# A change to a kernel

A Trainium2 kernel in Tile for eight cores. Each change is traced through the code before it is run; then its result is given, and at the end why.

## The inputs

From the reference program:

~~~python
kernel_name = 'mk_xattn_ffn_d2_seqx_r8_9ba844'
~~~

The reference program's inputs, by name, type and shape, before any split over the cores:

~~~text
x: bfloat16 [16, 128, 128]
ctx_768: bfloat16 [16, 128, 96]
L0_xattn_Wq: bfloat16 [128, 128]
L0_xattn_bq: bfloat16 [128]
L0_xattn_Wk: bfloat16 [96, 128]
L0_xattn_bk: bfloat16 [128]
L0_xattn_Wv: bfloat16 [96, 128]
L0_xattn_bv: bfloat16 [128]
L0_ffn_Wg: bfloat16 [128, 8]
L0_ffn_W1: bfloat16 [8, 128, 256]
L0_ffn_W2: bfloat16 [8, 256, 128]
L1_xattn_Wq: bfloat16 [128, 1024]
L1_xattn_Wk: bfloat16 [96, 1024]
L1_xattn_Wv: bfloat16 [96, 1024]
L1_xattn_Wo: bfloat16 [1024, 128]
L1_xattn_bo: bfloat16 [128]
L1_ffn_gate_wi: bfloat16 [128, 512]
L1_ffn_gate_bi: bfloat16 [512]
L1_ffn_gate_wo: bfloat16 [512, 128]
L1_ffn_gate_bo: bfloat16 [128]
L1_ffn_exp_wi: bfloat16 [8, 128, 512]
L1_ffn_exp_bi: bfloat16 [8, 512]
L1_ffn_exp_wo: bfloat16 [8, 512, 128]
L1_ffn_exp_bo: bfloat16 [8, 128]
~~~

## The kernel

This version passes the check below.

~~~python
import math
import concourse.bass as bass
from concourse import mybir
from concourse.masks import make_identity
ACT = mybir.ActivationFunctionType
ALU = mybir.AluOpType
AX = mybir.AxisListType
F32 = mybir.dt.float32
BF = mybir.dt.bfloat16
FH = mybir.dt.float16
LAM = 1.0507009873554804934193349852946
ALPHA = 1.6732632423543772848170429916717
EPS = 1e-5
ALL8 = ("core_a", "core_b", "hbm")
CAP = 32
OFF = 1000.0
def input_shard_spec():
    return {"x": (ALL8, None, None), "ctx_768": (ALL8, None, None)}
class Planner:
    LOOK = 0.5
    LAT = {"PE": 200, "DVE": 165, "ACT": 175, "POOL": 180, "DMA": 0}
    def __init__(self, banks):
        self.ops, self.writers, self.readers = [], {}, {}
        self.banks = banks
        self.bonus = 0
    def src(self, key, t):
        self.ops.append(dict(alts=[("DMA", t)], fn=None, deps=set(), ps=[], bonus=0))
        self.writers[key] = [len(self.ops) - 1]
    def op(self, alts, fn, w=(), r=(), acc=False):
        i = len(self.ops)
        deps = set()
        ps = [k for k in list(w) + list(r) if isinstance(k, Lazy)]
        for k in r:
            deps.update(self.writers[k])
            self.readers.setdefault(k, []).append(i)
        for k in w:
            if k in self.writers and not acc:
                deps.update(self.writers[k])
            deps.update(self.readers.get(k, ()))
            self.writers.setdefault(k, []).append(i)
        deps.discard(i)
        self.ops.append(dict(alts=alts, fn=fn, deps=deps, ps=ps, bonus=self.bonus))
    def plan(self):
        ops = self.ops
        n = len(ops)
        succ = [[] for _ in ops]
        for i, o in enumerate(ops):
            for d in o["deps"]:
                succ[d].append(i)
        rank = [0.0] * n
        for i in range(n - 1, -1, -1):
            o = ops[i]
            e, d = min(o["alts"], key=lambda a: a[1])
            rank[i] = (0 if e == "DMA" else d) + max((rank[j] + self.LAT[e] for j in succ[i]), default=0)
        rank = [r + o["bonus"] for r, o in zip(rank, ops)]
        last = {}
        for i, o in enumerate(ops):
            for p in o["ps"]:
                last.setdefault(p, set()).add(i)
        done = [None] * n
        eng_of = [None] * n
        free = {"PE": 0.0, "DVE": 0.0, "ACT": 0.0, "POOL": 0.0}
        live, bankfree = {}, [0.0] * self.banks
        order = []
        pending = []
        for i, o in enumerate(ops):
            if o["alts"][0][0] == "DMA":
                done[i] = o["alts"][0][1]
                eng_of[i] = "DMA"
            else:
                pending.append(i)
        while pending:
            cands = []
            for i in pending:
                o = ops[i]
                if any(done[d] is None for d in o["deps"]):
                    continue
                new = [p for p in o["ps"] if p not in live]
                t_bank = 0.0
                if new:
                    fr = sorted(bankfree)
                    if len(fr) < len(new):
                        continue
                    t_bank = fr[len(new) - 1] + (150 if fr[len(new) - 1] else 0)
                opts = []
                for e, d in o["alts"]:
                    t = max([free[e], t_bank] + [done[x] + (0 if eng_of[x] == e == "PE" else
                                                           125 if eng_of[x] == e else self.LAT[eng_of[x]])
                                                 for x in o["deps"]])
                    opts.append((t + d, t, -rank[i], i, e, d, new))
                opts.sort()
                cands.append(opts[0][1:])
            assert cands, "no schedule: psum banks"
            t0, _, _, e0, d0, _ = min(cands, key=lambda c: (c[0], c[1]))
            best = min((c for c in cands if c[3] == e0 and c[0] <= t0 + self.LOOK * d0), key=lambda c: (c[1], c[0]))
            t, _, i, e, d, new = best
            pending.remove(i)
            done[i] = t + d
            eng_of[i] = e
            free[e] = t + d + (4 if e == "PE" else 0)
            for p in new:
                bankfree.sort()
                bankfree.pop(0)
                live[p] = True
            for p in ops[i]["ps"]:
                last[p].discard(i)
                if not last[p]:
                    bankfree.append(done[i])
            order.append((t, i, e))
        self.end = max(d for d in done)
        order.sort()
        return order
class Lazy:
    def __init__(self, make):
        self.make, self.tile = make, None
    def __getitem__(self, k):
        if self.tile is None:
            self.tile = self.make()
        return self.tile[k]
def kernel(tc, ins, outs):
    nc = tc.nc
    out = outs[0]
    with (
        tc.sbuf_pool(name="w", bufs=1) as wp,
        tc.sbuf_pool(name="s", bufs=3) as sp,
        tc.psum_pool(name="ps", bufs=8) as pp,
    ):
        cnt = [0]
        def T(shape, dt=BF, name=None):
            cnt[0] += 1
            return wp.tile(shape, dt, name=(name or "t") + str(cnt[0]))
        def S(shape, dt=FH, tag="s"):
            return sp.tile(shape, dt, name=tag, tag=tag)
        def P(shape, dt=F32):
            return pp.tile(shape, dt, name="ps", tag="ps")
        mm = nc.tensor.matmul
        V = nc.vector
        A = nc.scalar
        G_ = nc.gpsimd
        A.preload_act_table_set("natural_log_exp_and_others")
        def load(shape, key, view=None, eng=None, sub=None):
            t = T(shape)
            (eng or nc.sync).dma_start(out=t[:] if sub is None else t[sub], in_=view if view is not None else ins[key][:, :])
            return t
        ctx = load([128, 2, 96], None, ins["ctx_768"].rearrange("b s d -> s b d"))
        x = load([128, 2, 128], None, ins["x"].rearrange("b s d -> s b d"))
        Wk0 = T([97, 128])
        nc.sync.dma_start(out=Wk0[0:96, :], in_=ins["L0_xattn_Wk"][:, :])
        nc.sync.dma_start(out=Wk0[96:97, :], in_=ins["L0_xattn_bk"][:].unsqueeze(0))
        Wq0 = load([128, 128], "L0_xattn_Wq")
        bq0 = load([128, 1], None, ins["L0_xattn_bq"][:].unsqueeze(1))
        Wv0 = T([97, 128])
        nc.sync.dma_start(out=Wv0[0:96, :], in_=ins["L0_xattn_Wv"][:, :])
        nc.sync.dma_start(out=Wv0[96:97, :], in_=ins["L0_xattn_bv"][:].unsqueeze(0))
        Wk1 = load([96, 1024], "L1_xattn_Wk")
        Wq1 = load([128, 1024], "L1_xattn_Wq")
        Wg = load([128, 8], "L0_ffn_Wg")
        W1 = load([128, 8, 256], None, ins["L0_ffn_W1"].rearrange("e d f -> d e f"))
        W2 = load([128, 8, 2, 128], None, ins["L0_ffn_W2"].rearrange("e (p c) d -> p e c d", c=2))
        Wv1 = load([96, 1024], "L1_xattn_Wv")
        Wo1 = load([128, 8, 128], None, ins["L1_xattn_Wo"].rearrange("(c p) d -> p c d", p=128))
        gwi = load([128, 512], "L1_ffn_gate_wi")
        gwo = load([128, 4, 128], None, ins["L1_ffn_gate_wo"].rearrange("(p c) d -> p c d", c=4))
        ewi = load([128, 8, 512], None, ins["L1_ffn_exp_wi"].rearrange("e d f -> d e f"))
        ewo = load([128, 8, 4, 128], None, ins["L1_ffn_exp_wo"].rearrange("e (p c) d -> p e c d", c=4))
        identb = T([128, 128])
        make_identity(nc, identb[:])
        ident = T([128, 128], FH)
        V.tensor_copy(out=ident[:], in_=identb[:])
        epsb = T([128, 1], F32)
        V.memset(epsb[:], EPS)
        lna = T([128, 1], F32)
        V.memset(lna[:], math.log(ALPHA))
        ones = T([128, 128], FH)
        V.memset(ones[:], 1.0)
        gboP = T([128, 128], FH)
        V.memset(gboP[:], 0.0)
        gboR = T([1, 128])
        G_.dma_start(out=gboR[:], in_=ins["L1_ffn_gate_bo"][:].unsqueeze(0))
        gbiP = T([128, 512])
        V.memset(gbiP[:], 0.0)
        G_.dma_start(out=gbiP[0:1, :], in_=ins["L1_ffn_gate_bi"][:].unsqueeze(0))
        ebiP = T([128, 512])
        V.memset(ebiP[:], 0.0)
        G_.dma_start(out=ebiP[0:8, :], in_=ins["L1_ffn_exp_bi"][:, :])
        eboP = T([128, 128])
        V.memset(eboP[:], 0.0)
        G_.dma_start(out=eboP[0:8, :], in_=ins["L1_ffn_exp_bo"][:, :])
        bo1B = T([128, 128])
        G_.dma_start(out=bo1B[:], in_=ins["L1_xattn_bo"][:].unsqueeze(0).to_broadcast([128, 128]))
        v1 = T([128, 2, 16, 65], FH)
        V.memset(v1[:, :, :, 64], 1.0)
        selE = T([128, 8, CAP])
        G_.memset(selE[:], 1.0)
        G_.affine_select(out=selE[:], in_=selE[:], compare_op=ALU.is_equal, fill=0.0,
                         base=0, pattern=[[-1, 8], [0, CAP]], channel_multiplier=1)
        tri = T([128, 128], FH)
        G_.memset(tri[:], 1.0)
        G_.affine_select(out=tri[:], in_=tri[:], compare_op=ALU.is_gt, fill=0.0,
                         base=0, pattern=[[1, 128]], channel_multiplier=-1)
        iot = T([128, CAP], mybir.dt.int32)
        G_.iota(iot[:], pattern=[[1, CAP]], base=-int(OFF), channel_multiplier=0)
        iotf = T([128, CAP], FH)
        G_.tensor_copy(out=iotf[:], in_=iot[:])
        perm = T([128, 2, 2, 128], FH)
        G_.memset(perm[:], 1.0)
        G_.affine_select(out=perm[:], in_=perm[:], compare_op=ALU.is_equal, fill=0.0,
                         base=0, pattern=[[128, 2], [-1, 2], [-2, 128]], channel_multiplier=1)
        G_.tensor_scalar(out=gboP[0:1, :], in0=gboR[:], scalar1=1.0 / LAM, scalar2=None, op0=ALU.mult)
        pl_ = Planner(8)
        op = pl_.op
        E = {"DVE": V, "ACT": A}
        for k, t in (("ctx", 2500), ("x", 2900), ("Wk0", 3400), ("Wq0", 3900), ("bq0", 4250), ("Wv0", 4950), ("Wk1", 5900),
                     ("Wq1", 6700), ("Wg", 7000), ("W1", 8700), ("W2", 10300), ("Wv1", 10900), ("Wo1", 12400),
                     ("gwi", 12700), ("gwo", 13100), ("ewi", 16300), ("ewo", 19500)):
            pl_.src(k, t)
        def PS(shape, dt=F32):
            return Lazy(lambda: P(shape, dt))
        def pe(cols, w, r, fn, acc=False, extra=0):
            op([("PE", sum(max(27, c * 0.83) for c in cols) + extra)], fn, w, r, acc)
        def dve(d, w, r, fn):
            op([("DVE", d)], lambda e: fn(), w, r)
        def act(d, w, r, fn):
            op([("ACT", d)], lambda e: fn(), w, r)
        def pool(d, w, r, fn):
            op([("POOL", d)], lambda e: fn(), w, r)
        def copy(e, out_, in_, scale=None):
            if e == "ACT":
                if scale is None:
                    A.copy(out_, in_)
                else:
                    A.mul(out_, in_, scale)
            elif scale is None:
                V.tensor_copy(out=out_, in_=in_)
            else:
                V.tensor_scalar(out=out_, in0=in_, scalar1=scale, scalar2=None, op0=ALU.mult)
        def evac(n, w, r, fn, half=False, only=None):
            alts = [("ACT", n * 0.836 + 50), ("DVE", n / (1.92 if half else 0.96) + 65)]
            if only:
                alts = [a for a in alts if a[0] == only]
            op(alts, fn, w, r)
        def stats(tag, xin, xk):
            mv, st = T([128, 2], F32), T([128, 6], F32)
            dve(202, [tag + "st"], [xk], lambda: V.bn_stats(out=st[:], in_=xin))
            dve(75, [tag + "mv"], [tag + "st"], lambda: V.bn_aggr(out=mv[:], in_=st[:]))
            lv, rs = T([128, 1], F32), T([128, 1], F32)
            act(188, [tag + "lv"], [tag + "mv"], lambda: A.activation(lv[:], mv[:, 1:2], ACT.Ln, bias=epsb[:], scale=1.0))
            act(94, [tag + "rs"], [tag + "lv"], lambda: A.activation(rs[:], lv[:], ACT.Exp, scale=-0.5))
            return mv, rs
        def layernorm(tag, xin, xk, xn):
            mv, rs = stats(tag, xin, xk)
            dve(256, [tag + "xn"], [tag + "mv", tag + "rs", xk], lambda: V.tensor_scalar(
                out=xn[:], in0=xin, scalar1=mv[:, 0:1], scalar2=rs[:], op0=ALU.subtract, op1=ALU.mult))
        def transposed(tag, src, sk, dst, dk):
            pT = PS([128, 128], FH)
            pe([128], [pT], [sk], lambda e: nc.tensor.transpose(pT[:], src[:], ident[:]))
            evac(128, [dk], [pT], lambda e: copy(e, dst, pT[:]), half=True, only="DVE")
        ctxT = T([97, 2, 128])
        V.memset(ctxT[96:97, :, :], 1.0)
        cT = ctxT[:].rearrange("p b k -> p (b k)")
        cT96 = ctxT[0:96, :, :].rearrange("p b k -> p (b k)")
        pc = PS([96, 2, 128], BF)
        def f(e):
            for b in range(2):
                nc.tensor.transpose(pc[:, b, :], ctx[:, b, :], identb[:])
        pe([128, 128], [pc], ["ctx"], f)
        dve(198, ["ctxT"], [pc], lambda: V.tensor_copy(out=ctxT[0:96, :, :], in_=pc[:]))
        pw, Wq0T = PS([128, 128], BF), T([128, 128])
        pe([128], [pw], ["Wq0"], lambda e: nc.tensor.transpose(pw[:], Wq0[:], identb[:]))
        evac(128, ["Wq0T"], [pw], lambda e: copy(e, Wq0T[:], pw[:]), half=True)
        pk, k0 = PS([128, 256]), T([128, 256], FH)
        pe([256], [pk], ["Wk0", "ctxT"], lambda e: mm(pk[:], lhsT=Wk0[:], rhs=cT, start=True, stop=True))
        evac(256, ["k0"], [pk], lambda e: copy(e, k0[:], pk[:], 1.0 / math.sqrt(128.0)))
        pM, M0 = PS([128, 256]), T([128, 256], FH)
        pe([256], [pM], ["Wq0T", "k0"], lambda e: mm(pM[:], lhsT=Wq0T[:], rhs=k0[:], start=True, stop=True))
        evac(256, ["M0"], [pM], lambda e: copy(e, M0[:], pM[:]))
        bqr = T([128, 128])
        dve(135, ["bqr"], ["bq0"], lambda: V.tensor_copy(out=bqr[:], in_=bq0[:].to_broadcast([128, 128])))
        pv, v0 = PS([128, 2, 128]), T([128, 2, 128], FH)
        def f(e):
            for b in range(2):
                mm(pv[:, b, :], lhsT=ctxT[:, b, :], rhs=Wv0[:], start=True, stop=True)
        pe([128, 128], [pv], ["ctxT", "Wv0"], f)
        evac(256, ["v0"], [pv], lambda e: copy(e, v0[:], pv[:]))
        x1 = T([128, 2, 128], F32, "x1")
        def attn0(b):
            xn, xnT = T([128, 128], FH), T([128, 128], FH)
            t = "a%d" % b
            layernorm(t, x[:, b, :], "x", xn)
            transposed(t, xn, t + "xn", xnT[:], t + "xnT")
            ps = PS([128, 128])
            pe([128], [ps], ["bqr", "k0"], lambda e: mm(ps[:], lhsT=bqr[:], rhs=k0[:, b * 128:(b + 1) * 128], start=True, stop=False))
            pe([128], [ps], [t + "xnT", "M0"], lambda e: mm(ps[:], lhsT=xnT[:], rhs=M0[:, b * 128:(b + 1) * 128], start=False, stop=True))
            nm, den, rden = T([128, 1], F32), T([128, 1], F32), T([128, 1], F32)
            p0, p0T = T([128, 128], FH), T([128, 128], FH)
            dve(198, [t + "nm"], [ps], lambda: V.tensor_reduce(out=nm[:], in_=ps[:], axis=AX.X, op=ALU.max, negate=True))
            act(344, [t + "p0"], [ps, t + "nm"], lambda: A.activation(p0[:], ps[:], ACT.Exp, bias=nm[:], scale=1.0, accum_out=den[:]))
            dve(75, [t + "rd"], [t + "p0"], lambda: V.reciprocal(rden[:], den[:]))
            transposed(t, p0, t + "p0", p0T[:], t + "p0T")
            po = PS([128, 128])
            pe([128], [po], [t + "p0T", "v0"], lambda e: mm(po[:], lhsT=p0T[:], rhs=v0[:, b, :], start=True, stop=True))
            dve(263, ["x1:%d" % b], [po, t + "rd", "x"], lambda: V.scalar_tensor_tensor(
                out=x1[:, b, :], in0=po[:], scalar=rden[:], in1=x[:, b, :], op0=ALU.mult, op1=ALU.add))
        attn0(0)
        attn0(1)
        Wq1T = T([128, 8, 128])
        k1 = T([128, 8, 256], FH)
        M1 = T([128, 2, 16, 128], FH)
        def k1_(q):
            pk1 = PS([128, 2, 256])
            def f(e):
                for i in range(2):
                    p_ = 2 * q + i
                    mm(pk1[:, i, :], lhsT=Wk1[:, p_ * 128:(p_ + 1) * 128], rhs=cT96, start=True, stop=True)
            pe([256, 256], [pk1], ["Wk1", "ctxT"], f)
            evac(512, ["k1:%d" % q], [pk1], lambda e: copy(e, k1[:, 2 * q:2 * q + 2, :], pk1[:], 0.125))
        for q in range(4):
            k1_(q)
        def wqt(q):
            pq = PS([128, 4, 128], BF)
            def f(e):
                for i in range(4):
                    nc.tensor.transpose(pq[:, i, :], Wq1[:, (4 * q + i) * 128:(4 * q + i + 1) * 128], identb[:])
            pe([128] * 4, [pq], ["Wq1"], f)
            evac(512, ["Wq1T:%d" % q], [pq], lambda e: copy(e, Wq1T[:, 4 * q:4 * q + 4, :], pq[:]), half=True)
        for q in range(2):
            wqt(q)
        def m1(q):
            pms = [PS([128, 2, 2, 128]) for _ in range(2)]
            def f(e):
                for i in range(2):
                    for j in range(2):
                        p_ = 2 * q + i
                        mm(pms[j][:, i], lhsT=Wq1T[64 * j:64 * j + 64, p_, :], rhs=k1[64 * j:64 * j + 64, p_, :], start=True, stop=True)
            pe([256] * 4, pms, ["k1:%d" % q, "Wq1T:%d" % (q // 2)], f, extra=216)
            for j in range(2):
                dst = M1[:, :, 4 * q + j:4 * q + j + 3:2, :].rearrange("p b j k -> p j b k")
                evac(512, ["M1:%d:%d" % (q, j)], [pms[j]], lambda e, j=j, dst=dst: copy(e, dst, pms[j][:]))
        for q in range(4):
            m1(q)
        def v1_(b, q):
            pv1 = PS([128, 8, 64])
            pe([512], [pv1], ["ctxT", "Wv1"], lambda e: mm(pv1[:], lhsT=ctxT[0:96, b, :], rhs=Wv1[:, q * 512:(q + 1) * 512], start=True, stop=True))
            evac(512, ["v1:%d:%d" % (b, q)], [pv1], lambda e: copy(e, v1[:, b, 8 * q:8 * q + 8, 0:64], pv1[:]))
        xcT = T([128, 2, 128], FH)
        xf0 = xcT[:].rearrange("p b k -> p (b k)")
        rss, w0s = [], []
        def moe0_in(b):
            t = "m%d" % b
            mv, rs = stats(t, x1[:, b, :], "x1:%d" % b)
            rss.append(rs)
            xc = T([128, 128], FH)
            dve(196, [t + "xc"], [t + "mv", "x1:%d" % b], lambda: V.tensor_scalar(
                out=xc[:], in0=x1[:, b, :], scalar1=mv[:, 0:1], scalar2=None, op0=ALU.subtract))
            transposed(t, xc, t + "xc", xcT[:, b, :], t + "xcT")
        moe0_in(0)
        moe0_in(1)
        def gate0(b):
            t = "m%d" % b
            rs = rss[b]
            pl = PS([128, 8])
            pe([8], [pl], [t + "xcT", "Wg"], lambda e: mm(pl[:], lhsT=xcT[:, b, :], rhs=Wg[:], start=True, stop=True))
            lg, t8, nm0 = T([128, 8], F32), T([128, 8], F32), T([128, 1], F32)
            eg, wg, ws, rw, w0 = T([128, 8], F32), T([128, 8], F32), T([128, 1], F32), T([128, 1], F32), T([128, 8], F32)
            dve(80, [t + "lg"], [pl], lambda: V.tensor_copy(out=lg[:], in_=pl[:]))
            dve(77, [t + "t8"], [t + "lg"], lambda: V.max(out=t8[:], in_=lg[:]))
            dve(70, [t + "nm"], [t + "t8", t + "rs"], lambda: V.scalar_tensor_tensor(
                out=nm0[:], in0=t8[:, 0:1], scalar=-1.0, in1=rs[:], op0=ALU.mult, op1=ALU.mult))
            act(287, [t + "eg"], [t + "nm", t + "lg", t + "rs"], lambda: A.activation(eg[:], lg[:], ACT.Exp, bias=nm0[:], scale=rs[:]))
            dve(138, [t + "wg"], [t + "eg", t + "t8"], lambda: V.scalar_tensor_tensor(
                out=wg[:], in0=lg[:], scalar=t8[:, 1:2], in1=eg[:], op0=ALU.is_ge, op1=ALU.mult, accum_out=ws[:]))
            dve(75, [t + "rw"], [t + "wg"], lambda: V.reciprocal(rw[:], ws[:]))
            dve(194, [t + "w0"], [t + "rw"], lambda: V.tensor_scalar(
                out=w0[:], in0=wg[:], scalar1=rw[:], scalar2=rs[:], op0=ALU.mult, op1=ALU.mult))
            w0s.append(w0)
        gate0(0)
        gate0(1)
        accs = [x1] + [T([128, 2, 128], F32) for _ in range(8)]
        x2 = accs[8]
        def expert0(e_):
            ph = PS([128, 2, 256])
            def f(e):
                for c in range(2):
                    mm(ph[:, c, :], lhsT=W1[:, e_, c::2], rhs=xf0, start=True, stop=True)
            pe([256, 256], [ph], ["m0xcT", "m1xcT", "W1"], f)
            h = T([128, 2, 256], FH)
            def relu(e):
                if e == "ACT":
                    A.activation(h[:], ph[:], ACT.Relu)
                else:
                    V.tensor_scalar(out=h[:], in0=ph[:], scalar1=0.0, scalar2=None, op0=ALU.max)
            evac(512, ["h0:%d" % e_], [ph], relu)
            for b in range(2):
                py = PS([128, 128])
                def f(e, b=b, py=py):
                    for c in range(2):
                        mm(py[:], lhsT=h[:, c, b * 128:(b + 1) * 128], rhs=W2[:, e_, c, :], start=(c == 0), stop=(c == 1))
                pe([128, 128], [py], ["h0:%d" % e_, "W2"], f)
                src = "x1:%d" % b if e_ == 0 else "acc:%d:%d" % (e_, b)
                dst = "x2:%d" % b if e_ == 7 else "acc:%d:%d" % (e_ + 1, b)
                dve(263, [dst], [py, src, "m%dw0" % b], lambda b=b, py=py: V.scalar_tensor_tensor(
                    out=accs[e_ + 1][:, b, :], in0=py[:], scalar=w0s[b][:, e_:e_ + 1], in1=accs[e_][:, b, :],
                    op0=ALU.mult, op1=ALU.add))
        for e_ in range(8):
            expert0(e_)
        for b in range(2):
            for q in range(2):
                v1_(b, q)
        x2b = T([128, 2, 128], F32, "x2b")
        for b in range(2):
            pool(381, ["x2b:%d" % b], ["x2:%d" % b], lambda b=b: G_.tensor_tensor(
                out=x2b[:, b, :], in0=x2[:, b, :], in1=bo1B[:], op=ALU.add))
        eboS = T([128, 2, 128], F32)
        pe_ = PS([128, 2, 128])
        def f(e):
            for g in range(2):
                mm(pe_[:, g, :], lhsT=selE[:, 4 * g:4 * g + 4, :], rhs=eboP[:], start=True, stop=True)
        pe([128, 128], [pe_], ["Wv1"], f)
        evac(256, ["eboS"], [pe_], lambda e: copy(e, eboS[:], pe_[:], 1.0 / LAM))
        x3 = T([128, 2, 128], F32, "x3")
        x3h = T([128, 2, 128], FH, "x3h")
        def attn1(b):
            t = "b%d" % b
            xn, xnT = T([128, 128], FH), T([128, 128], FH)
            layernorm(t, x2[:, b, :], "x2:%d" % b, xn)
            transposed(t, xn, t + "xn", xnT[:], t + "xnT")
            pT1 = T([128, 16, 128], BF)
            o1 = T([128, 16, 64], FH)
            oT = T([128, 8, 128], FH)
            of = o1[:].rearrange("p h d -> p (h d)")
            acc1 = PS([128, 128])
            def unit(g):
                u = "%s:%d" % (t, g)
                pst = PS([128, 4, 128])
                def f(e):
                    for i in range(4):
                        mm(pst[:, i, :], lhsT=M1[:, b, 4 * g + i, :], rhs=xnT[:], start=True, stop=True)
                pe([128] * 4, [pst], [t + "xnT", "M1:%d:0" % g, "M1:%d:1" % g], f)
                act(478, [u + "p"], [pst], lambda: A.activation(pT1[:, 4 * g:4 * g + 4, :], pst[:], ACT.Exp))
                pav = PS([128, 4, 65])
                def f(e):
                    for i in range(4):
                        h_ = 4 * g + i
                        mm(pav[:, i, :], lhsT=pT1[:, h_, :], rhs=v1[:, b, h_, :], start=True, stop=True)
                pe([65] * 4, [pav], [u + "p", "v1:%d:%d" % (b, g // 2)], f)
                rd = T([128, 4], F32)
                dve(90, [u + "rd"], [pav], lambda: V.reciprocal(rd[:], pav[:, :, 64]))
                dve(335, [u + "o"], [pav, u + "rd"], lambda: V.tensor_tensor(
                    out=o1[:, 4 * g:4 * g + 4, :], in0=pav[:, :, 0:64],
                    in1=rd[:].unsqueeze(2).to_broadcast([128, 4, 64]), op=ALU.mult))
                pot = PS([128, 2, 128], FH)
                def f(e):
                    for i in range(2):
                        c = 2 * g + i
                        nc.tensor.transpose(pot[:, i, :], of[:, c * 128:(c + 1) * 128], ident[:])
                pe([128, 128], [pot], [u + "o"], f)
                evac(256, [u + "oT"], [pot], lambda e: copy(e, oT[:, 2 * g:2 * g + 2, :], pot[:]), half=True)
                def f(e):
                    for i in range(2):
                        c = 2 * g + i
                        mm(acc1[:], lhsT=oT[:, c, :], rhs=Wo1[:, c, :], start=(c == 0), stop=(c == 7))
                pe([128, 128], [acc1], [u + "oT", "Wo1"], f)
            for g in range(4):
                unit(g)
            dve(202, ["x3:%d" % b], [acc1, "x2b:%d" % b], lambda: V.tensor_tensor(
                out=x3[:, b, :], in0=acc1[:], in1=x2b[:, b, :], op=ALU.add))
            pool(230, ["x3h:%d" % b], ["x3:%d" % b], lambda: G_.tensor_copy(out=x3h[:, b, :], in_=x3[:, b, :]))
        pl_.bonus = 1500
        attn1(0)
        pl_.bonus = 0
        attn1(1)
        xns, masks, Gs, Gws = [], [], [], []
        def gate1(b):
            t = "g%d" % b
            xn, xT = T([128, 128], FH), T([128, 128], FH)
            layernorm(t, x3[:, b, :], "x3:%d" % b, xn)
            xns.append(xn)
            transposed(t, xn, t + "xn", xT[:], t + "xT")
            pg = PS([128, 128])
            def half(q):
                u = "%s:%d" % (t, q)
                phg = PS([128, 2, 128])
                def f(e):
                    for i in range(2):
                        c = 2 * q + i
                        mm(phg[:, i, :], lhsT=gbiP[:, c::4], rhs=ones[:], start=(i == 0), stop=False, skip_group_check=True)
                pe([128] * 2, [phg], ["x2:%d" % b], f)
                def f(e):
                    for i in range(2):
                        c = 2 * q + i
                        mm(phg[:, i, :], lhsT=gwi[:, c::4], rhs=xT[:], start=False, stop=True, skip_group_check=True)
                pe([128] * 2, [phg], [t + "xT", "gwi"], f)
                E_, h_ = T([128, 2, 128], F32), T([128, 2, 128], FH)
                act(358, [u + "E"], [phg], lambda: A.activation(E_[:], phg[:], ACT.Exp, bias=lna[:], scale=1.0))
                dve(202, [u + "t"], [u + "E"], lambda: V.tensor_scalar(
                    out=E_[:], in0=E_[:], scalar1=ALPHA, scalar2=ALPHA, op0=ALU.min, op1=ALU.subtract))
                dve(335, [u + "h"], [u + "t", phg], lambda: V.scalar_tensor_tensor(
                    out=h_[:], in0=phg[:], scalar=0.0, in1=E_[:], op0=ALU.max, op1=ALU.add))
                if q == 0:
                    pe([128], [pg], ["x2:%d" % b], lambda e: mm(pg[:], lhsT=ones[:], rhs=gboP[:], start=True, stop=False))
                def f(e):
                    for i in range(2):
                        c = 2 * q + i
                        mm(pg[:], lhsT=h_[:, i, :], rhs=gwo[:, c, :], start=False, stop=(c == 3))
                pe([128] * 2, [pg], [u + "h", "gwo"], f)
            half(0)
            half(1)
            t8, mask = T([128, 8], F32), T([128, 8], FH)
            ws, rw, w1, qq = T([128, 1], F32), T([128, 1], F32), T([128, 8], FH), T([128, 8], FH)
            G = T([128, 8, CAP], FH)
            Gs.append(G)
            masks.append(mask)
            dve(198, [t + "t8"], [pg], lambda: V.max(out=t8[:], in_=pg[:]))
            dve(133, [t + "mask"], [pg, t + "t8"], lambda: V.tensor_scalar(
                out=mask[:], in0=pg[:, 0:8], scalar1=t8[:, 1:2], scalar2=None, op0=ALU.is_ge))
            ppos = PS([128, 8])
            def f(e):
                if b == 1:
                    mm(ppos[:], lhsT=ones[:], rhs=masks[0][:], start=True, stop=False)
                mm(ppos[:], lhsT=tri[:], rhs=mask[:], start=(b == 0), stop=True)
            pe([8] * (1 + b), [ppos], [t + "mask"] + (["g0mask"] if b else []), f)
            dve(77, [t + "qq"], [t + "mask", ppos], lambda: V.scalar_tensor_tensor(
                out=qq[:], in0=mask[:], scalar=-OFF, in1=ppos[:], op0=ALU.mult, op1=ALU.add))
            dve(335, [t + "G"], [t + "qq"], lambda: V.tensor_tensor(
                out=G[:], in0=qq[:].unsqueeze(2).to_broadcast([128, 8, CAP]),
                in1=iotf[:].unsqueeze(1).to_broadcast([128, 8, CAP]), op=ALU.is_equal))
            dve(70, [t + "ws"], [t + "t8"], lambda: V.tensor_tensor(out=ws[:], in0=t8[:, 0:1], in1=t8[:, 1:2], op=ALU.add))
            dve(75, [t + "rw"], [t + "ws"], lambda: V.reciprocal(rw[:], ws[:]))
            dve(133, [t + "w1"], [t + "rw", pg], lambda: V.tensor_scalar(
                out=w1[:], in0=pg[:, 0:8], scalar1=rw[:], scalar2=LAM, op0=ALU.mult, op1=ALU.mult))
            Gw = T([128, 8, CAP], FH)
            Gws.append(Gw)
            pool(569, [t + "Gw"], [t + "G", t + "w1"], lambda: G_.tensor_tensor(
                out=Gw[:], in0=G[:], in1=w1[:].unsqueeze(2).to_broadcast([128, 8, CAP]), op=ALU.mult))
        gate1(0)
        gate1(1)
        pxg, xg = PS([128, 256]), T([128, 256], FH)
        for b in range(2):
            pe([256], [pxg], ["g%dG" % b, "g%dxn" % b], lambda e, b=b: mm(pxg[:], lhsT=xns[b][:], rhs=Gs[b][:], start=(b == 0), stop=(b == 1)))
        evac(256, ["xg"], [pxg], lambda e: copy(e, xg[:], pxg[:]))
        pos = []
        for j in range(2):
            po = PS([128, 128])
            pos.append(po)
            def f(e, j=j, po=po):
                for b in range(2):
                    mm(po[:], lhsT=perm[:, b, j, :], rhs=x3h[:, b, :], start=(b == 0), stop=False)
            pe([128, 128], [po], ["x3h:0", "x3h:1"], f)
        hx = [T([128, 8, CAP], FH) for _ in range(4)]
        def expert1(c):
            u = "x%d" % c
            ph = PS([128, 8, CAP])
            pe([256], [ph], ["ewi"], lambda e: mm(ph[:], lhsT=ebiP[:, c::4], rhs=selE[:], start=True, stop=False, skip_group_check=True))
            def f(e):
                for x_ in range(8):
                    mm(ph[:, x_, :], lhsT=ewi[:, x_, c::4], rhs=xg[:, x_ * CAP:(x_ + 1) * CAP], start=False, stop=True,
                       skip_group_check=True)
            pe([32] * 8, [ph], ["xg", "ewi"], f)
            E_, R_ = T([128, 8, CAP], FH), T([128, 8, CAP], FH)
            act(358, [u + "E"], [ph], lambda: A.activation(E_[:], ph[:], ACT.Exp, bias=lna[:], scale=1.0))
            dve(135, [u + "t"], [u + "E"], lambda: V.tensor_scalar(
                out=E_[:], in0=E_[:], scalar1=ALPHA, scalar2=ALPHA, op0=ALU.min, op1=ALU.subtract))
            if c == 1:
                act(264, [u + "R"], [ph], lambda: A.activation(R_[:], ph[:], ACT.Relu))
                dve(202, [u + "h"], [u + "t", u + "R"], lambda: V.tensor_tensor(out=hx[c][:], in0=R_[:], in1=E_[:], op=ALU.add))
            else:
                dve(335, [u + "h"], [u + "t", ph], lambda: V.scalar_tensor_tensor(
                    out=hx[c][:], in0=ph[:], scalar=0.0, in1=E_[:], op0=ALU.max, op1=ALU.add))
        for c in range(4):
            expert1(c)
        pGT, GwT = PS([128, 2, 2, 128], FH), T([128, 2, 256], FH)
        for b in range(2):
            def f(e, b=b):
                for g in range(2):
                    nc.tensor.transpose(pGT[:, g, b, :], Gws[b][:, 4 * g:4 * g + 4, :], ident[:])
            pe([128, 128], [pGT], ["g%dGw" % b], f)
        evac(512, ["GwT"], [pGT], lambda e: copy(e, GwT[:], pGT[:].rearrange("p g b t -> p g (b t)")), half=True)
        pys = [PS([128, 128]) for _ in range(2)]
        for c in range(4):
            def f(e, c=c):
                for x_ in range(8):
                    r0 = (x_ % 4) * CAP
                    mm(pys[x_ // 4][r0:r0 + CAP, :], lhsT=hx[c][:, x_, :], rhs=ewo[:, x_, c, :],
                       start=(c == 0), stop=(c == 3), skip_group_check=True, tile_position=(0, r0))
            pe([128, 128], pys, ["x%dh" % c, "ewo"], f)
        y = T([128, 2, 128], FH)
        for g in range(2):
            dve(202, ["y:%d" % g], [pys[g], "eboS"], lambda g=g: V.tensor_tensor(out=y[:, g, :], in0=pys[g][:], in1=eboS[:, g, :], op=ALU.add))
        xo = T([128, 2, 128], BF, "xo")
        for j in range(2):
            def f(e, j=j):
                for g in range(2):
                    mm(pos[j][:], lhsT=GwT[:, g, j::2], rhs=y[:, g, :], start=False, stop=(g == 1))
            pe([128, 128], [pos[j]], ["GwT", "y:0", "y:1"], f)
            evac(128, ["xo:%d" % j], [pos[j]], lambda e, j=j: copy(e, xo[:, j, :], pos[j][:]), only=("DVE", "ACT")[j])
        order = pl_.plan()
        ET = mybir.EngineType
        with tc.manual_schedule(engines={ET.PE, ET.Activation, ET.DVE}):
            for _, i, e in order:
                pl_.ops[i]["fn"](e)
        every = T([128, 8, 256], BF, "every")
        with tc.collective(replica_groups=[list(range(8))], shared_outs=[every[:]], sems=1) as cc:
            (recv,) = cc.sems
            inc = cc.remote_dma_broadcast_einops(every[:], xo[:].rearrange("p b d -> p (b d)"), remote_sem=recv, repeat="R p f -> S p R f")
            cc.wait_inc(recv, inc, acquire=[every[:]])
        nc.sync.dma_start(out=out[:, :, :].rearrange("b s d -> (b s d)").rearrange("(r p f) -> p r f", r=8, p=128),
                          in_=every[:])
~~~

## The check

Each version is built for the chip and then run in the instruction-level simulator with its race detector on. The run must end, and the outputs must be finite and agree with the reference within bounds. A version can fail by a data race, a semaphore race, a deadlock, NaN or inf, wrong values, a read of memory that it has not written, or a refusal by the build. The simulator fills memory that was never written with NaN and refuses most reads of bytes that still belong to an earlier tile. Tile gives a tile its slot at its first write; tiles of one tag take their slots in the order in which the code first writes them, while other ready work may be reordered; a deadlock over slots is found when the kernel is built.

## Change 1, to the kernel above

~~~diff
--- before.py
+++ after.py
@@ -11,6 +11,7 @@
 LAM = 1.0507009873554804934193349852946
 ALPHA = 1.6732632423543772848170429916717
 EPS = 1e-5
+RLO, RHI = math.exp(-60.0), math.exp(60.0)
 ALL8 = ("core_a", "core_b", "hbm")
 CAP = 32
 OFF = 1000.0
@@ -419,6 +420,7 @@
         evac(256, ["eboS"], [pe_], lambda e: copy(e, eboS[:], pe_[:], 1.0 / LAM))
         x3 = T([128, 2, 128], F32, "x3")
         x3h = T([128, 2, 128], FH, "x3h")
+        rdA = T([128, 32], F32)
         def attn1(b):
             t = "b%d" % b
             xn, xnT = T([128, 128], FH), T([128, 128], FH)
@@ -443,11 +445,12 @@
                         h_ = 4 * g + i
                         mm(pav[:, i, :], lhsT=pT1[:, h_, :], rhs=v1[:, b, h_, :], start=True, stop=True)
                 pe([65] * 4, [pav], [u + "p", "v1:%d:%d" % (b, g // 2)], f)
-                rd = T([128, 4], F32)
-                dve(90, [u + "rd"], [pav], lambda: V.reciprocal(rd[:], pav[:, :, 64]))
+                r0 = 16 * b + 4 * g
+                rd = rdA[:, r0:r0 + 4]
+                dve(90, [u + "rd", "rdA"], [pav], lambda: V.reciprocal(rd, pav[:, :, 64]))
                 dve(335, [u + "o"], [pav, u + "rd"], lambda: V.tensor_tensor(
                     out=o1[:, 4 * g:4 * g + 4, :], in0=pav[:, :, 0:64],
-                    in1=rd[:].unsqueeze(2).to_broadcast([128, 4, 64]), op=ALU.mult))
+                    in1=rd.unsqueeze(2).to_broadcast([128, 4, 64]), op=ALU.mult))
                 pot = PS([128, 2, 128], FH)
                 def f(e):
                     for i in range(2):
@@ -470,6 +473,7 @@
         pl_.bonus = 0
         attn1(1)
         xns, masks, Gs, Gws = [], [], [], []
+        qqA = T([128, 16], FH)
         def gate1(b):
             t = "g%d" % b
             xn, xT = T([128, 128], FH), T([128, 128], FH)
@@ -506,7 +510,7 @@
             half(0)
             half(1)
             t8, mask = T([128, 8], F32), T([128, 8], FH)
-            ws, rw, w1, qq = T([128, 1], F32), T([128, 1], F32), T([128, 8], FH), T([128, 8], FH)
+            ws, rw, w1, qq = T([128, 1], F32), T([128, 1], F32), T([128, 8], FH), qqA[:, 8 * b:8 * b + 8]
             G = T([128, 8, CAP], FH)
             Gs.append(G)
             masks.append(mask)
@@ -519,10 +523,10 @@
                     mm(ppos[:], lhsT=ones[:], rhs=masks[0][:], start=True, stop=False)
                 mm(ppos[:], lhsT=tri[:], rhs=mask[:], start=(b == 0), stop=True)
             pe([8] * (1 + b), [ppos], [t + "mask"] + (["g0mask"] if b else []), f)
-            dve(77, [t + "qq"], [t + "mask", ppos], lambda: V.scalar_tensor_tensor(
-                out=qq[:], in0=mask[:], scalar=-OFF, in1=ppos[:], op0=ALU.mult, op1=ALU.add))
+            dve(77, [t + "qq", "qqA"], [t + "mask", ppos], lambda: V.scalar_tensor_tensor(
+                out=qq, in0=mask[:], scalar=-OFF, in1=ppos[:], op0=ALU.mult, op1=ALU.add))
             dve(335, [t + "G"], [t + "qq"], lambda: V.tensor_tensor(
-                out=G[:], in0=qq[:].unsqueeze(2).to_broadcast([128, 8, CAP]),
+                out=G[:], in0=qq.unsqueeze(2).to_broadcast([128, 8, CAP]),
                 in1=iotf[:].unsqueeze(1).to_broadcast([128, 8, CAP]), op=ALU.is_equal))
             dve(70, [t + "ws"], [t + "t8"], lambda: V.tensor_tensor(out=ws[:], in0=t8[:, 0:1], in1=t8[:, 1:2], op=ALU.add))
             dve(75, [t + "rw"], [t + "ws"], lambda: V.reciprocal(rw[:], ws[:]))
@@ -534,6 +538,18 @@
                 out=Gw[:], in0=G[:], in1=w1[:].unsqueeze(2).to_broadcast([128, 8, CAP]), op=ALU.mult))
         gate1(0)
         gate1(1)
+        good, g1, g2, g3 = T([128, 48], FH), T([128, 32], F32), T([128, 16], F32), T([128, 16], F32)
+        pool(200, ["ck1"], ["rdA"], lambda: G_.tensor_scalar(
+            out=g1[:], in0=rdA[:], scalar1=RLO, scalar2=RHI, op0=ALU.max, op1=ALU.min))
+        pool(200, ["good"], ["ck1", "rdA"], lambda: G_.tensor_tensor(out=good[:, 0:32], in0=g1[:], in1=rdA[:], op=ALU.is_equal))
+        pool(200, ["ck2"], ["qqA"], lambda: G_.tensor_scalar(
+            out=g2[:], in0=qqA[:], scalar1=CAP - OFF - 0.5, scalar2=None, op0=ALU.is_ge))
+        pool(200, ["ck3"], ["qqA"], lambda: G_.tensor_scalar(
+            out=g3[:], in0=qqA[:], scalar1=-0.5, scalar2=None, op0=ALU.is_lt))
+        pool(200, ["good"], ["ck2", "ck3"], lambda: G_.tensor_tensor(out=good[:, 32:48], in0=g2[:], in1=g3[:], op=ALU.not_equal))
+        pck, ck = PS([128, 48]), T([128, 1], mybir.dt.int32)
+        pe([48], [pck], ["good"], lambda e: mm(pck[:], lhsT=ones[:], rhs=good[:], start=True, stop=True))
+        dve(110, ["ck"], [pck], lambda: V.tensor_reduce(out=ck[:], in_=pck[:], axis=AX.X, op=ALU.min))
         pxg, xg = PS([128, 256]), T([128, 256], FH)
         for b in range(2):
             pe([256], [pxg], ["g%dG" % b, "g%dxn" % b], lambda e, b=b: mm(pxg[:], lhsT=xns[b][:], rhs=Gs[b][:], start=(b == 0), stop=(b == 1)))
@@ -593,11 +609,117 @@
                     mm(pos[j][:], lhsT=GwT[:, g, j::2], rhs=y[:, g, :], start=False, stop=(g == 1))
             pe([128, 128], [pos[j]], ["GwT", "y:0", "y:1"], f)
             evac(128, ["xo:%d" % j], [pos[j]], lambda e, j=j: copy(e, xo[:, j, :], pos[j][:]), only=("DVE", "ACT")[j])
+        def ln_direct(xin):
+            st, mv, lv, rs = S([128, 6], F32, "fst"), S([128, 2], F32, "fmv"), S([128, 1], F32, "flv"), S([128, 1], F32, "frs")
+            V.bn_stats(out=st[:], in_=xin)
+            V.bn_aggr(out=mv[:], in_=st[:])
+            A.activation(lv[:], mv[:, 1:2], ACT.Ln, bias=epsb[:], scale=1.0)
+            A.activation(rs[:], lv[:], ACT.Exp, scale=-0.5)
+            xn = S([128, 128], FH, "fxn")
+            V.tensor_scalar(out=xn[:], in0=xin, scalar1=mv[:, 0:1], scalar2=rs[:], op0=ALU.subtract, op1=ALU.mult)
+            return xn
+        def selu_direct(ph, tag):
+            E_, h_ = S([128, 256], F32, "fE"), S([128, 256], FH, tag)
+            A.activation(E_[:], ph, ACT.Exp, bias=lna[:], scale=1.0)
+            V.tensor_scalar(out=E_[:], in0=E_[:], scalar1=ALPHA, scalar2=ALPHA, op0=ALU.min, op1=ALU.subtract)
+            V.scalar_tensor_tensor(out=h_[:], in0=ph, scalar=0.0, in1=E_[:], op0=ALU.max, op1=ALU.add)
+            return h_
+        def safe_layers():
+            y3 = T([128, 2, 128], F32)
+            xT = T([128, 2, 128], FH)
+            for b in range(2):
+                pT = P([128, 128], FH)
+                nc.tensor.transpose(pT[:], ln_direct(x2[:, b, :])[:], ident[:])
+                V.tensor_copy(out=xT[:, b, :], in_=pT[:])
+                o1, oT = S([128, 16, 64], FH, "fo1"), S([128, 8, 128], FH, "foT")
+                of = o1[:].rearrange("p h d -> p (h d)")
+                for g in range(4):
+                    psc = P([128, 4, 128])
+                    mm(psc[:], lhsT=xT[:, b, :], rhs=M1[:, b, 4 * g:4 * g + 4, :], start=True, stop=True)
+                    nmx, dn, rd = S([128, 4], F32, "fnm"), S([128, 4], F32, "fdn"), S([128, 4], F32, "frd")
+                    V.tensor_reduce(out=nmx[:], in_=psc[:], axis=AX.X, op=ALU.max, negate=True)
+                    p = S([128, 4, 128], FH, "fp")
+                    for i in range(4):
+                        A.activation(p[:, i, :], psc[:, i, :], ACT.Exp, bias=nmx[:, i:i + 1], scale=1.0, accum_out=dn[:, i:i + 1])
+                    V.reciprocal(rd[:], dn[:])
+                    ppT = P([128, 4, 128], FH)
+                    for i in range(4):
+                        nc.tensor.transpose(ppT[:, i, :], p[:, i, :], ident[:])
+                    pT1 = S([128, 4, 128], FH, "fpT")
+                    V.tensor_copy(out=pT1[:], in_=ppT[:])
+                    pav = P([128, 4, 64])
+                    for i in range(4):
+                        mm(pav[:, i, :], lhsT=pT1[:, i, :], rhs=v1[:, b, 4 * g + i, 0:64], start=True, stop=True)
+                    V.tensor_tensor(out=o1[:, 4 * g:4 * g + 4, :], in0=pav[:], in1=rd[:].unsqueeze(2).to_broadcast([128, 4, 64]), op=ALU.mult)
+                for g in range(2):
+                    pot = P([128, 4, 128], FH)
+                    for i in range(4):
+                        c = 4 * g + i
+                        nc.tensor.transpose(pot[:, i, :], of[:, c * 128:(c + 1) * 128], ident[:])
+                    A.copy(oT[:, 4 * g:4 * g + 4, :], pot[:])
+                acc = P([128, 128])
+                for c in range(8):
+                    mm(acc[:], lhsT=oT[:, c, :], rhs=Wo1[:, c, :], start=(c == 0), stop=(c == 7))
+                V.tensor_tensor(out=y3[:, b, :], in0=acc[:], in1=x2b[:, b, :], op=ALU.add)
+            xT3 = T([128, 2, 128], FH)
+            for b in range(2):
+                pT = P([128, 128], FH)
+                nc.tensor.transpose(pT[:], ln_direct(y3[:, b, :])[:], ident[:])
+                V.tensor_copy(out=xT3[:, b, :], in_=pT[:])
+            xf = xT3[:].rearrange("p b k -> p (b k)")
+            hg = []
+            for c in range(4):
+                ph = P([128, 256])
+                for b in range(2):
+                    mm(ph[:, b * 128:(b + 1) * 128], lhsT=gbiP[:, c::4], rhs=ones[:], start=(b == 0), stop=False, skip_group_check=True)
+                mm(ph[:], lhsT=gwi[:, c::4], rhs=xf, start=False, stop=True, skip_group_check=True)
+                hg.append(selu_direct(ph[:], "fh%d" % c))
+            wms = []
+            for b in range(2):
+                pg = P([128, 128])
+                mm(pg[:], lhsT=ones[:], rhs=gboP[:], start=True, stop=False)
+                for c in range(4):
+                    mm(pg[:], lhsT=hg[c][:, b * 128:(b + 1) * 128], rhs=gwo[:, c, :], start=False, stop=(c == 3))
+                t8, g8, ws, rw, wm = S([128, 8], F32, "ft8"), S([128, 8], F32, "fg8"), S([128, 1], F32, "fws"), S([128, 1], F32, "frw"), S([128, 8], F32, "fwm")
+                V.max(out=t8[:], in_=pg[:])
+                V.tensor_copy(out=g8[:], in_=pg[:, 0:8])
+                V.tensor_tensor(out=ws[:], in0=t8[:, 0:1], in1=t8[:, 1:2], op=ALU.add)
+                V.reciprocal(rw[:], ws[:])
+                V.scalar_tensor_tensor(out=wm[:], in0=g8[:], scalar=t8[:, 1:2], in1=g8[:], op0=ALU.is_ge, op1=ALU.mult)
+                V.tensor_scalar(out=wm[:], in0=wm[:], scalar1=rw[:], scalar2=LAM, op0=ALU.mult, op1=ALU.mult)
+                wms.append(wm)
+            eboH, selH = S([128, 128], FH, "febo"), S([128, 256], BF, "fsel")
+            A.mul(eboH[:], eboP[:], 1.0 / LAM)
+            for e in range(8):
+                V.tensor_copy(out=selH[:], in_=selE[:, e, 0:1].to_broadcast([128, 256]))
+                hh = []
+                for c in range(4):
+                    ph = P([128, 256])
+                    mm(ph[:], lhsT=ebiP[:, c::4], rhs=selH[:], start=True, stop=False)
+                    mm(ph[:], lhsT=ewi[:, e, c::4], rhs=xf, start=False, stop=True)
+                    hh.append(selu_direct(ph[:], "fh%d" % c))
+                for b in range(2):
+                    py = P([128, 128])
+                    mm(py[:], lhsT=selH[:, 0:128], rhs=eboH[:], start=True, stop=False)
+                    for c in range(4):
+                        mm(py[:], lhsT=hh[c][:, b * 128:(b + 1) * 128], rhs=ewo[:, e, c, :], start=False, stop=(c == 3))
+                    V.scalar_tensor_tensor(out=y3[:, b, :], in0=py[:], scalar=wms[b][:, e:e + 1], in1=y3[:, b, :], op0=ALU.mult, op1=ALU.add)
+            yh = T([128, 2, 128], FH)
+            V.tensor_copy(out=yh[:], in_=y3[:])
+            for j in range(2):
+                po = P([128, 128])
+                for b in range(2):
+                    mm(po[:], lhsT=perm[:, b, j, :], rhs=yh[:, b, :], start=(b == 0), stop=(b == 1))
+                V.tensor_copy(out=xo[:, j, :], in_=po[:])
         order = pl_.plan()
         ET = mybir.EngineType
         with tc.manual_schedule(engines={ET.PE, ET.Activation, ET.DVE}):
             for _, i, e in order:
                 pl_.ops[i]["fn"](e)
+        EN = (ET.PE, ET.Activation, ET.DVE)
+        nok = nc.values_load(ck[0:1, 0:1], engines=EN, min_val=0, max_val=128)
+        with tc.If(nok < 128):
+            safe_layers()
         every = T([128, 8, 256], BF, "every")
         with tc.collective(replica_groups=[list(range(8))], shared_outs=[every[:]], sems=1) as cc:
             (recv,) = cc.sems
~~~

### Trace

1. The hunks in order.
 - `RLO, RHI`: two constants.
 - `rdA` [128,32] F32 replaces the per-unit `rd`. The slice is `16*b+4*g`, with extra planner key `"rdA"`.
 - `qqA` [128,16] FH replaces `qq`, slice `8*b`, with key `"qqA"`.
 - Check block: five POOL ops into `g1`, `g2`, `g3`, `good`; one matmul into the new PSUM tile `pck` [128,48]; one reduce into `ck` int32.
 - `ln_direct`, `selu_direct`, `safe_layers`: unplanned code on PE, ACT and DVE, with pool `s` tags (bufs 3), new `wp` tiles and PSUM tag `ps`.
 - After the manual schedule: `nc.values_load(ck[0:1, 0:1], engines=EN, ...)` and `tc.If(nok < 128)`.

2. `rdA` coverage. At b=0,g=0 the slice is 0:4; at b=0,g=3 it is 12:16; at b=1,g=0 it is 16:20; at b=1,g=3 it is 28:32. All 32 columns are written before `ck1`, whose `r=["rdA"]` collects all eight writers. `rd` and `r0` are locals of `unit`, so each lambda sees its own slice. `rd.unsqueeze(2)` acts on an access pattern already sliced.

3. Does the shared key create a cycle in the planner? In `op`, a non-acc write adds `deps.update(self.writers[k])`, so the eight reciprocals form a chain in program order, b=0 first. Every dependency points to a smaller index, so the graph stays acyclic. Could b=1 fill all eight banks while waiting for b=0? `pl_.bonus = 1500` ranks b=0 ahead, and the b=1 layernorm follows the b=0 one. A live set of eight banks made only of waiting tiles would trip `assert cands`. Within b=0, units come in rank order and each frees its `pst` and `pav`. No trip found here fills the banks, though only the planner's arithmetic settles it fully.

4. `qqA`. b=0 writes 0:8 and b=1 writes 8:16. `ck2` and `ck3` read key `"qqA"`, hence both writers. The values are `mask*-1000 + pos`. Routed tokens hold -1000 to -969 when the position is 0 to 31; fp16 steps by 0.5 there, so they are exact. Unrouted tokens hold pos ≥ 0. `g2` is qq ≥ -968.5 and `g3` is qq < -0.5. A routed token in capacity gives (0,1), an unrouted one (1,0), an overflowing one (1,1). `not_equal` gives 1, 1, 0, as the test intends.

5. `good`. Columns 0:32 come from clamp equality and 32:48 from `not_equal`; together that is all 48. The second write is ordered after the first by `writers["good"]`, and the matmul reads key `"good"`, so it depends on both. NaN cannot come from unwritten columns. The POOL operands are all SBUF, which respects the Trainium skill's PSUM page: GpSimd cannot touch PSUM.

6. `pck`: `ones` FH [128,128] transposed times `good` FH [128,48] yields column counts up to 128 in every row. It is 192 bytes, one bank, with `start=True`. The minimum is 128 when all checks hold. `V.tensor_reduce` reads PSUM on VectorE and writes int32 to SBUF; 128 is an exact integer, and a minimum accumulates no sum. The slot is taken when `pe` runs and returned after `ck`, both known to the planner through `ps`. PE waits on POOL, which waits on earlier DVE work (`qqA`, `rdA`); `order` is sorted by start time, so no earlier instruction needs a later one.

7. Is `ck` visible to the register loads? The reduce is in the manual schedule, and `values_load` names the tile slice, so Tile adds the semaphore on each of the three engines. The value lies inside min_val 0 and max_val 128.

8. Does the If body use an engine without the register? `ln_direct` uses V and A; `selu_direct` A and V; `safe_layers` adds `mm` and `nc.tensor.transpose`. There is no `G_`, no `sync`, and no `nc.any`. `EN` covers PE, Activation and DVE, which is all of them.

9. Slots inside the If. Tags `fh0` to `fh3` have three buffers each; `hg` holds one per tag until both gates read it, and `hh` one per tag per expert. Expert 0 takes a second slot, expert 1 a third, and expert 2 waits for the release of `hg`, whose readers are earlier. `fwm`: two live tiles of three. `selH` is allocated once and rewritten; its readers in each expert precede the next rewrite, ordered by tracked WAR. `ps` tiles: at most a few live at a time of eight; planner tiles have all their readers before the branch. No cycle follows.

10. PSUM shapes and groups in the body. `psc` [128,4,128] F32 is 2048 bytes, one bank. `ppT` FH is 1024 bytes. In the gate, `ph` has `start=(b == 0)` on columns 0:128, then `start=False` on 128:256. By the Trainium skill's PSUM page the first clears the bits of the whole bank, so the second overwrites, and the `gwi` matmul then adds to both. The experts use one 256-column start, then accumulate. Engine operands from PSUM are one per VectorE instruction.

11. Are the fallback values right, should it run? `psc` = xT.T·M1 gives [query, head, key]; the max is subtracted and `dn` accumulates per head. Transposed `p` times `v1[..., 0:64]` gives unnormalised outputs, multiplied by `rd`. `selH` has row e equal to one, so `ebiP` contributes expert e's bias; `eboH` is divided by LAM and `wm` multiplied by LAM, matching `eboS` and `w1`. The final `perm` writes both halves of `xo`, as in the planned path.

12. `xo` in both paths. Planned evacuations write both halves first. If the branch is skipped, the collective reads those; if taken, the writes in the body are tracked WAW and precede the collective's read. Names read in the body (`x2`, `x2b`, `M1`, `v1`, `perm`, `gboP`) all have writers before.

13. Space. New `s` tags are about 27 KiB plus a few KiB in `wp`; the weights and work tiles come near 115 KiB. This is far below 208 KiB.

14. Forecast: no certain fault was met. The riskiest new access is the register load of `ck` with the branch over PE, ACT and DVE; it is closed by `engines=EN` matching the body's engines and by the planner edge from `good` to `pck` to `ck`. The remaining doubts are builder rules on the branch and on the int32 minimum, which the lines do not show to fail. A pass is expected.

Verdict before the run: it passes the check (chance of passing: 75 in 100).

### Result

The version was refused by the build.

~~~text
AssertionError: tensor_tensor on nc.gpsimd: is_equal with in0 dt.float32, in1 dt.float32 and out dt.float16 has no Pool-engine datapath: with a floating-point out the Pool engine runs only pow, or add, subtract and mult on floating-point inputs (neuron-cc: NCC_IBIR766 "the Pool engine only supports pow/add/subtract/mult for float TensorTensor", or NCC_IXCG966 / NCC_IXCG083 when in0 is a 32- or 64-bit integer); use nc.vector.tensor_tensor
~~~

## Trying a fix

The build refuses `tensor_tensor` on `nc.gpsimd` with `is_equal`, both inputs float32 and a float16 output. That is the first `good` operation of change 1: `g1` and `rdA` are F32 and `good` is FH. In a `tensor_tensor` with a floating-point output the Pool engine runs only pow, or add, subtract and mult on floating-point inputs. Step 5 checked only that the Pool operands lie in SBUF. The same slip stands in the second `good` write, `not_equal` over the F32 tiles `g2` and `g3`, which the build would refuse next. As `tensor_tensor` with a floating-point output, both comparisons need an engine that has them, and the message names `nc.vector.tensor_tensor`. The planner must be told as well, so `pool` becomes `dve` with `V` inside. The existing Pool `tensor_tensor` operations are add and mult, and stay.

~~~diff
--- before.py
+++ after.py
@@ -542,10 +542,10 @@
         pool(200, ["ck1"], ["rdA"], lambda: G_.tensor_scalar(
             out=g1[:], in0=rdA[:], scalar1=RLO, scalar2=RHI, op0=ALU.max, op1=ALU.min))
-        pool(200, ["good"], ["ck1", "rdA"], lambda: G_.tensor_tensor(out=good[:, 0:32], in0=g1[:], in1=rdA[:], op=ALU.is_equal))
+        dve(100, ["good"], ["ck1", "rdA"], lambda: V.tensor_tensor(out=good[:, 0:32], in0=g1[:], in1=rdA[:], op=ALU.is_equal))
         pool(200, ["ck2"], ["qqA"], lambda: G_.tensor_scalar(
             out=g2[:], in0=qqA[:], scalar1=CAP - OFF - 0.5, scalar2=None, op0=ALU.is_ge))
         pool(200, ["ck3"], ["qqA"], lambda: G_.tensor_scalar(
             out=g3[:], in0=qqA[:], scalar1=-0.5, scalar2=None, op0=ALU.is_lt))
-        pool(200, ["good"], ["ck2", "ck3"], lambda: G_.tensor_tensor(out=good[:, 32:48], in0=g2[:], in1=g3[:], op=ALU.not_equal))
+        dve(80, ["good"], ["ck2", "ck3"], lambda: V.tensor_tensor(out=good[:, 32:48], in0=g2[:], in1=g3[:], op=ALU.not_equal))
         pck, ck = PS([128, 48]), T([128, 1], mybir.dt.int32)
         pe([48], [pck], ["good"], lambda e: mm(pck[:], lhsT=ones[:], rhs=good[:], start=True, stop=True))
~~~

Both comparisons now run on VectorE from SBUF tiles, with the same keys, so `pck` still follows both halves of `good`. No tile or byte is added. The planner's order shifts slightly, with no new dependency. What remains is what the first refusal may hide: the Pool `tensor_scalar` forms with `is_ge` and `is_lt`, the int32 minimum, the register load and the branch body, none of which is shown to have been built yet. Chance of passing: 66 in 100.

The patched version passed the check.

The pass confirms the cause, and the patch cures the fault for the check; it was not run on a chip. Both comparisons keep their operands and planner keys, and only their place on Pool is given up. `ck1`, `ck2` and `ck3` stay there and built. "Step 5 checked only that the Pool operands lie in SBUF" is too narrow: it also checked column coverage and write order. The other printed Pool `tensor_tensor` calls add or multiply. No run tested the `not_equal` line alone.

## Why change 1 failed

The list of operations that the Pool engine runs in a two-tensor instruction with a floating-point output comes from the build's message. Operands in SBUF do not satisfy it; operation and dtypes count too. Before the change these lines did not exist, and the starting kernel kept within the list: `x2b` adds and `Gw` multiplies on `G_`, while the `is_equal` that makes `G` runs on `V`.

On a chip. The build refuses this version, so no program exists and nothing reaches a chip.

The trace in hindsight. Step 5 went wrong. "The POOL operands are all SBUF" settles the memory and not the operation, and step 4 accepted `not_equal` for its truth table alone. The printed code gave a warning, since its two-tensor comparison runs on `V`, but the exact list stands in the message, so the code alone made the refusal a suspicion and not a certainty.

Step 14 placed the remaining doubt on the branch and the int32 minimum, past the five new Pool lines. The patched version keeps both, and passed. Step 13's figure of about 27 KiB is low: the shapes of the new `s` tags sum to 10,432 bytes per partition, or about 30.6 KiB with three buffers each before padding. Its 115 KiB is low too: the tiles of the pool `w` outside `safe_layers` sum to about 125 KiB per partition. The patched version allocates the same tiles, so the conclusion that they fit holds.

To carry over. When a change puts a `tensor_tensor` with a floating-point output on `nc.gpsimd`, check the operation and the dtypes against what the Pool engine runs, not only whether the operands lie in SBUF.
